# Whole graph-layer kernel: node projection tables, a pipelined edge loop with gathers and windows, duplicate-free scatter-add into four accumulators, final layer norm

A Trainium2 kernel in raw Bass, reviewed for correctness before it was run.

## The reference

~~~python
import numpy as np
import jax
import jax.numpy as jnp
def _softmax(x, axis=-1):
    return jax.nn.softmax(x, axis=axis)
def _gelu(x):
    return jax.nn.gelu(x, approximate=True)
def _silu(x):
    return jax.nn.silu(x)
def _sigmoid(x):
    return jax.nn.sigmoid(x)
def _layernorm(x, axis=-1, eps=1e-05):
    m = jnp.mean(x, axis=axis, keepdims=True)
    v = jnp.var(x, axis=axis, keepdims=True)
    return (x - m) / jnp.sqrt(v + eps)
def _scatter_add(tgt, idx, src, axis=0):
    return tgt.at[idx].add(src)
def _segment_sum(src, seg, n):
    return jax.ops.segment_sum(src, seg, n)
kernel_name = 'mk_gnn_resnorm_d1_gnn_r8_1a9384'
def setup_inputs(seed: int=0):
    np.random.seed(seed)
    _w = jnp.asarray
    def _rec_inputs():
        import jax
        import jax.numpy as jnp
        _gk = jax.random.key(seed)
        x = -0.0006008 + 1.001 * jax.random.normal(jax.random.fold_in(_gk, 1), (6250, 128), jnp.float32)
        _s = jax.random.randint(jax.random.fold_in(_gk, 2), (50000,), 0, 6250, jnp.int32)
        _d = jax.random.randint(jax.random.fold_in(_gk, 3), (50000,), 0, 6250, jnp.int32)
        _loop = jnp.arange(6250, dtype=jnp.int32)
        src = jnp.concatenate([_s, _d, _loop])
        dst = jnp.concatenate([_d, _s, _loop])
        _o = jnp.argsort(dst, stable=True)
        src = src[_o]
        dst = dst[_o]
        edge_attr_128 = 0.000167468 + 1.0002 * jax.random.normal(jax.random.fold_in(_gk, 11), (106250, 128), jnp.float32)
        return (x, src, dst, edge_attr_128)
    x, src, dst, edge_attr_128 = _rec_inputs()
    def _L0_gnn_setup():
        import jax, jax.numpy as jnp
        import numpy as np
        N_NODES = 2500
        N_EDGES = 40000
        D = 128
        LN_EPS = 1e-05
        key = jax.random.key(seed)
        k1, k2, k3, k4 = jax.random.split(key, 4)
        x = jax.random.normal(k1, (N_NODES, D), dtype=jnp.float32)
        edge_index = jax.random.randint(k2, (2, N_EDGES), 0, N_NODES, dtype=jnp.int64)
        edge_attr = jax.random.normal(k3, (N_EDGES, D), dtype=jnp.float32)
        W = jax.random.normal(k4, (3 * D, D), dtype=jnp.float32) / np.sqrt(3 * D)
        b = jnp.zeros((D,), dtype=jnp.float32)
        gamma = jnp.ones((D,), dtype=jnp.float32)
        beta = jnp.zeros((D,), dtype=jnp.float32)
        return {'x': x, 'edge_index': edge_index, 'edge_attr': edge_attr, 'W': W, 'b': b, 'gamma': gamma, 'beta': beta}
    _L0_gnn_all = _L0_gnn_setup()
    _L0_gnn_in = {k: v for k, v in _L0_gnn_all.items() if k in ('W', 'b', 'gamma', 'beta')}
    del _L0_gnn_all
    return {'x': x, 'src': src, 'dst': dst, 'edge_attr_128': edge_attr_128, 'L0_gnn_W': _L0_gnn_in['W'], 'L0_gnn_b': _L0_gnn_in['b'], 'L0_gnn_gamma': _L0_gnn_in['gamma'], 'L0_gnn_beta': _L0_gnn_in['beta']}
def reference(x, src, dst, edge_attr_128, L0_gnn_W, L0_gnn_b, L0_gnn_gamma, L0_gnn_beta):
    import jax
    import jax.numpy as jnp
    def _L0_gnn_ref(x, edge_index, edge_attr, W, b, gamma, beta):
        import jax, jax.numpy as jnp
        import numpy as np
        N_NODES = 2500
        N_EDGES = 40000
        D = 128
        LN_EPS = 1e-05
        row, col = (edge_index[0], edge_index[1])
        msg_in = jnp.concatenate([x[row], x[col], edge_attr], axis=-1)
        h = msg_in @ W + b
        mu = jnp.mean(h, axis=-1, keepdims=True)
        var = jnp.mean(jnp.square(h - mu), axis=-1, keepdims=True)
        h = (h - mu) * jax.lax.rsqrt(var + LN_EPS) * gamma + beta
        msg = jax.nn.relu(h)
        out = jax.ops.segment_sum(msg, row, num_segments=x.shape[0])
        return out
    edge_index = jnp.stack([src, dst])
    x = _layernorm(x + _L0_gnn_ref(x, edge_index, edge_attr_128, L0_gnn_W, L0_gnn_b, L0_gnn_gamma, L0_gnn_beta), axis=-1)
    return x
_drawn_inputs = setup_inputs
def setup_inputs(seed=0):
    import zlib
    import numpy as np
    out = dict(_drawn_inputs(seed))
    spreads = {'L0_gnn_b': (0.0, 0.1), 'L0_gnn_gamma': (1.0, 0.2), 'L0_gnn_beta': (0.0, 0.1)}
    factors = {}
    for name, (base, spread) in spreads.items():
        noise = np.random.default_rng([zlib.crc32(name.encode()), seed]).standard_normal(out[name].shape)
        drawn = base * np.exp(spread * noise) if base else spread * noise
        out[name] = jnp.asarray(drawn.astype(out[name].dtype))
    for name, factor in factors.items():
        out[name] = (out[name] * factor).astype(out[name].dtype)
    return out
~~~

## The kernel

A first version; none has passed the check yet.

The kernel folds the mean of the message layer norm into the weights, so edge messages need only a sum of squares. It projects all nodes once into two DRAM tables. It then walks the edges in groups of 512, fetching source rows by indirect DMA and destination rows through a 128-row window selected by a one-hot matmul. Equal sources inside a 128-edge tile are summed by an equality matmul, and one representative per source is scatter-added into one of four accumulators. The accumulators, the first seeded with `x`, are then summed and normalised.

~~~python
from contextlib import ExitStack
import concourse.bass as bass
from concourse import mybir
ALU = mybir.AluOpType
ACT = mybir.ActivationFunctionType
AX = mybir.AxisListType
F32 = mybir.dt.float32
BF16 = mybir.dt.bfloat16
I32 = mybir.dt.int32
P = 128
D = 128
TILES = 4
GROUP = TILES * P
EPS = 1e-5
ACCS = TILES
C_ID, C_POW, C_THR, C_IOTA, C_DUMP, C_END = 0, P, P + 2, P + 4, P + 5, P + 6
def shapes(nodes, edges):
    rows = -(-nodes // P)
    pairs = -(-edges // (2 * GROUP))
    return rows, pairs
def constants(nodes):
    import numpy as np
    c = np.zeros((P, C_END), np.float32)
    c[:, C_ID:C_ID + P] = np.eye(P)
    p = np.arange(P)
    low = p < P // 2
    c[:, C_POW] = np.where(low, 4.0 ** (p - 32.0), 0)
    c[:, C_POW + 1] = np.where(low, 0, 4.0 ** (p - 96.0))
    c[:, C_THR] = np.where(low, 2 * 4.0 ** (p - 32.0), 3e38)
    c[:, C_THR + 1] = np.where(low, 2.0 ** -100, 2 * 4.0 ** (p - 96.0))
    c[:, C_IOTA] = p
    c[:, C_DUMP] = shapes(nodes, P)[0] * P + p
    return c
def gnn_kernel(nc, x, src, dst, edge, W, b, gamma, beta, consts, out):
    N, E = x.shape[0], edge.shape[0]
    R, PAIRS = shapes(N, E)
    NPAD = P * R
    AROWS = NPAD + P
    WIN_MAX = NPAD - P
    FULLP, LASTR = N // R, N % R
    LASTE = E - (PAIRS - 1) * 2 * GROUP
    TAIL = LASTE - GROUP
    assert 0 < TAIL <= GROUP and PAIRS > 2 and PAIRS <= P
    RW = R * D
    HALF = 112
    xa_rows = nc.dram_tensor("xa_rows", [NPAD, D], F32, kind="Internal").ap()
    xb_rows = nc.dram_tensor("xb_rows", [NPAD, D], F32, kind="Internal").ap()
    acc = [nc.dram_tensor(f"acc{k}", [AROWS, D], F32, kind="Internal").ap() for k in range(ACCS)]
    with ExitStack() as ctx:
        def sb(name, shape, dt=F32):
            return ctx.enter_context(nc.sbuf_tensor(name, shape, dt))
        def ps(name, shape, dt=F32):
            return ctx.enter_context(nc.psum_tensor(name, shape, dt))
        def sem(name):
            return ctx.enter_context(nc.semaphore(name))
        big = sb("big", [P, ACCS, AROWS])
        con = sb("con", [P, C_END])
        ident_h = sb("ident_h", [P, P], BF16)
        ones = sb("ones", [P, P])
        w = sb("w", [P, 3, D])
        wmean = sb("wmean", [P, 4])
        bias2 = sb("bias2", [P, 2, D])
        gamma_b = sb("gamma_b", [P, D])
        beta_b = sb("beta_b", [P, D])
        eps = sb("eps", [P, 1])
        ids_i = sb("ids_i", [P, 2, 2 * GROUP], I32)
        ids_f = sb("ids_f", [P, 2, 2 * GROUP])
        low_i = sb("low_i", [P, 2, 2 * GROUP], I32)
        low_h = sb("low_h", [P, 2, 2 * GROUP], BF16)
        high_h = sb("high_h", [P, 2, 2 * GROUP], BF16)
        src_f = sb("src_f", [P, PAIRS, 2, TILES])
        src_i = sb("src_i", [P, PAIRS, 2, TILES], I32)
        dst_i = sb("dst_i", [P, PAIRS, 2, TILES], I32)
        to_dump = sb("to_dump", [P, PAIRS, 2, TILES])
        span = sb("span", [P, 4, 2])
        diag = sb("diag", [P, 3, 2, P])
        win_f = sb("win_f", [P, PAIRS, 2])
        win_i = sb("win_i", [P, 2, 2, PAIRS], I32)
        x_now = sb("x_now", [P, 2, D])
        xT = sb("xT", [P, 2, P])
        ea = sb("ea", [P, 2, TILES, D])
        eaT = sb("eaT", [P, 2, TILES, P])
        window = sb("window", [P, 2, D])
        same = sb("same", [P, 2, TILES, P])
        hot = sb("hot", [P, 2, TILES, P])
        gat = sb("gat", [P, 2, TILES, D])
        squared = sb("squared", [P, 2, TILES, D], BF16)
        squares = sb("squares", [P, 2, TILES])
        std = sb("std", [P, 2, TILES])
        rstd = sb("rstd", [P, 2, TILES])
        msg = sb("msg", [P, 2, TILES, D])
        summed = sb("summed", [P, 2, TILES, D])
        over = sb("over", [P, TILES, 2])
        dup = sb("dup", [P, TILES])
        shift = sb("shift", [P, TILES])
        src_now = [sb(f"src_now{s}", [P, TILES], I32) for s in range(2)]
        dst_now = [sb(f"dst_now{s}", [P, TILES], I32) for s in range(2)]
        row_now = [sb(f"row_now{s}", [P, TILES], I32) for s in range(2)]
        mean = sb("mean", [P, R])
        var = sb("var", [P, R])
        sdev = sb("sdev", [P, R])
        rdev = sb("rdev", [P, R])
        pT = ps("pT", [P, TILES, P])
        pS = ps("pS", [P, GROUP])
        pD = ps("pD", [P, GROUP])
        pH = [ps(f"pH{s}", [P, TILES, D]) for s in range(2)]
        pM = ps("pM", [P, TILES, D])
        pW = ps("pW", [P, TILES, 2])
        ident = con[:, C_ID:C_ID + P]
        x_sb = big[:, 0, :]
        zeros = big[:, 3, :]
        con_in = sem("con_in")
        small_in = sem("small_in")
        x_in = sem("x_in")
        ids_in = sem("ids_in")
        pads_set = sem("pads_set")
        dve_step = sem("dve_step")
        prep_ready = sem("prep_ready")
        prep_pe = sem("prep_pe")
        windows_ready = sem("windows_ready")
        x_placed = sem("x_placed")
        x_turned = sem("x_turned")
        xT_copied = sem("xT_copied")
        node_done = sem("node_done")
        node_kept = sem("node_kept")
        tables_out = sem("tables_out")
        acc_set = sem("acc_set")
        ea_in = [sem(f"ea_in{s}") for s in range(2)]
        window_in = [sem(f"window_in{s}") for s in range(2)]
        gat_in = [sem(f"gat_in{s}") for s in range(2)]
        outside_in = [sem(f"outside_in{s}") for s in range(2)]
        acc_added = [sem(f"acc_added{k}") for k in range(ACCS)]
        gather_go = sem("gather_go")
        scatter_go = sem("scatter_go")
        ids_ready = sem("ids_ready")
        ea_turned = sem("ea_turned")
        eaT_copied = sem("eaT_copied")
        src_spread = sem("src_spread")
        dst_spread = sem("dst_spread")
        same_built = sem("same_built")
        hot_built = sem("hot_built")
        weighed = sem("weighed")
        over_found = sem("over_found")
        dup_found = sem("dup_found")
        shift_found = sem("shift_found")
        rows_ready = sem("rows_ready")
        h_ready = sem("h_ready")
        squares_done = sem("squares_done")
        std_ready = sem("std_ready")
        rstd_ready = sem("rstd_ready")
        scaled = sem("scaled")
        z_ready = sem("z_ready")
        msg_ready = sem("msg_ready")
        combined = sem("combined")
        summed_ready = sem("summed_ready")
        CH = 7
        assert R % CH == 0
        CHUNKS = R // CH
        back_in = [sem(f"back_in{c}") for c in range(CHUNKS)]
        half_sum = sem("half_sum")
        centred = sem("centred")
        fin_squares = sem("fin_squares")
        fin_var = sem("fin_var")
        fin_std = sem("fin_std")
        fin_done = sem("fin_done")
        stored = sem("stored")
        def wait(eng, s, value):
            if not isinstance(value, int) or value > 0:
                eng.wait_ge(s, value)
        def run_pairs(eng, step):
            for s in range(2):
                step(0, s)
            with eng.Fori(1, PAIRS - 1) as q:
                for s in range(2):
                    step(q, s)
            for s in range(2):
                step(PAIRS - 1, s)
        def after(q, s):
            if s == 0:
                return q, 1
            if isinstance(q, int) and q == PAIRS - 1:
                return None
            return q + 1, 0
        def node_steps(eng, step):
            step(0, 0)
            step(1, 1)
            with eng.Fori(1, R // 2) as i:
                step(2 * i, 0)
                step(2 * i + 1, 1)
            if R % 2:
                step(R - 1, 0)
        block = ctx.enter_context(nc.Block())
        @block.sync
        def _(sp):
            sp.dma_start(con[:], consts).then_inc(con_in, 16)
            sp.dma_start(w[:], W.rearrange("(c k) n -> k c n", k=P)).then_inc(small_in, 16)
            for row, to in ((b, bias2[:, 0, :]), (gamma, gamma_b[:]), (beta, beta_b[:])):
                sp.dma_start(to, row.rearrange("(a d) -> a d", a=1).to_broadcast([P, D])).then_inc(small_in, 16)
            wait(sp, pads_set, 1)
            for a, z in ((0, HALF), (HALF, FULLP)):
                sp.dma_start(x_sb[a:z, 0:RW], x[a * R:z * R, :].rearrange("(p j) d -> p (j d)", j=R)).then_inc(x_in, 16)
            sp.dma_start(x_sb[FULLP:FULLP + 1, 0:LASTR * D],
                         x[FULLP * R:N, :].rearrange("(p j) d -> p (j d)", p=1)).then_inc(x_in, 16)
            wait(sp, pads_set, 2)
            full = PAIRS - 1
            for n, ids in enumerate((src, dst)):
                for a, z in ((0, full // 16 * 16), (full // 16 * 16, full)):
                    sp.dma_start(ids_i[a:z, n, :], ids[a * 2 * GROUP:z * 2 * GROUP].rearrange("(p e) -> p e", e=2 * GROUP)
                                 ).then_inc(ids_in, 16)
                sp.dma_start(ids_i[full:full + 1, n, 0:LASTE],
                             ids[full * 2 * GROUP:E].rearrange("(p e) -> p e", p=1)).then_inc(ids_in, 16)
            sp.dma_start(acc[0][0:N, :], x).then_inc(acc_set, 16)
            wait(sp, pads_set, 3)
            sp.dma_start(acc[0][N:AROWS, :].rearrange("(p j) d -> p (j d)", j=2),
                         zeros[0:(AROWS - N) // 2, 0:2 * D]).then_inc(acc_set, 16)
            for k in range(1, ACCS):
                sp.dma_start(acc[k].rearrange("(p j) d -> p (j d)", p=P), zeros).then_inc(acc_set, 16)
            wait(sp, node_kept, R)
            for n, t in enumerate((xa_rows, xb_rows)):
                sp.dma_start(t.rearrange("(p j) d -> p (j d)", p=P), big[:, 1 + n, 0:RW]).then_inc(tables_out, 16)
            wait(sp, tables_out, 32)
            wait(sp, windows_ready, 1)
            def step(q, s):
                g = 2 * q + s
                wait(sp, ea_turned, g - 1)
                if isinstance(q, int) and g == 2 * PAIRS - 1:
                    at, pt = g * GROUP, TAIL // TILES
                    sp.dma_start(ea[0:pt, s, :, :], edge[at:at + pt * TILES, :].rearrange("(p k) d -> p k d", k=TILES)
                                 ).then_inc(ea_in[s], 16)
                    if TAIL % TILES:
                        sp.dma_start(ea[pt:pt + 1, s, 0:TAIL % TILES, :],
                                     edge[at + pt * TILES:E, :].rearrange("(p k) d -> p k d", p=1)).then_inc(ea_in[s], 16)
                else:
                    sp.dma_start(ea[:, s, :, :], edge[bass.ds(g * GROUP, GROUP), :].rearrange("(p k) d -> p k d", k=TILES)
                                 ).then_inc(ea_in[s], 16)
                wait(sp, h_ready, g - 1)
                start = sp.value_load(win_i[0:1, 0, s, bass.ds(q, 1)], min_val=0, max_val=WIN_MAX)
                sp.dma_start(window[:, s, :], xb_rows[bass.ds(start, P), :]).then_inc(window_in[s], 16)
            run_pairs(sp, step)
            for k in range(ACCS):
                wait(sp, acc_added[k], 16 * 2 * PAIRS)
            for c in range(CHUNKS):
                for k in range(ACCS):
                    sp.dma_start(big[:, k, c * CH * D:(c + 1) * CH * D],
                                 acc[k][0:NPAD, :].rearrange("(p j) d -> p j d", p=P)[:, c * CH:(c + 1) * CH, :]
                                 .rearrange("p j d -> p (j d)")).then_inc(back_in[c], 16)
            n = 0
            for c in range(CHUNKS):
                wait(sp, fin_done, c + 1)
                j0, j1 = c * CH, (c + 1) * CH
                head = out[0:FULLP * R, :].rearrange("(p j) d -> p j d", j=R)
                for a, z in ((0, HALF), (HALF, FULLP)):
                    sp.dma_start(head[a:z, j0:j1, :], big[a:z, 0, j0 * D:j1 * D].rearrange("p (j d) -> p j d", d=D)
                                 ).then_inc(stored, 16)
                    n += 1
                if j0 < LASTR:
                    m = min(j1, LASTR)
                    sp.dma_start(out[FULLP * R + j0:FULLP * R + m, :].rearrange("(p j) d -> p j d", p=1),
                                 big[FULLP:FULLP + 1, 0, j0 * D:m * D].rearrange("p (j d) -> p j d", d=D)).then_inc(stored, 16)
                    n += 1
            wait(sp, stored, 16 * n)
        @block.gpsimd
        def _(pool):
            pool.memset(x_sb, 0.0).then_inc(pads_set, 1)
            pool.memset(ids_i[:, 0, :], NPAD - 1)
            pool.memset(ids_i[:, 1, :], N - 1).then_inc(pads_set, 1)
            pool.memset(zeros, 0.0).then_inc(pads_set, 1)
            def place(j, slot):
                wait(pool, x_turned, j - 1)
                pool.tensor_copy(x_now[:, slot, :], x_sb[:, bass.ds(j * D, D)]).then_inc(x_placed, 1)
            wait(pool, x_in, 16 * 3)
            node_steps(pool, place)
            wait(pool, tables_out, 32)
            def gather(q, s):
                g = 2 * q + s
                wait(pool, ids_ready, g + 1)
                wait(pool, h_ready, g - 1)
                pool.sem_inc(gather_go, 1)
                for k in range(TILES):
                    pool.indirect_dma_start(gat[:, s, k, :], None, xa_rows,
                                            bass.IndirectOffsetOnAxis(ap=src_now[s][:, k:k + 1], axis=0)
                                            ).then_inc(gat_in[s], 16)
                outside = pool.value_load(win_i[0:1, 1, s, bass.ds(q, 1)], min_val=0, max_val=1)
                with pool.If(outside):
                    wait(pool, gat_in[s], 16 * TILES * (q + 1))
                    pool.sem_inc(gather_go, 1)
                    for k in range(TILES):
                        pool.indirect_dma_start(gat[:, s, k, :], None, xb_rows,
                                                bass.IndirectOffsetOnAxis(ap=dst_now[s][:, k:k + 1], axis=0),
                                                compute_op=ALU.add).then_inc(outside_in[s], 16)
                with pool.Else():
                    pool.sem_inc(outside_in[s], 16 * TILES)
            def scatter(q, s):
                g = 2 * q + s
                wait(pool, rows_ready, g + 1)
                wait(pool, summed_ready, g + 1)
                for k in range(TILES):
                    wait(pool, acc_added[k], 16 * g)
                    pool.sem_inc(scatter_go, 1)
                    pool.indirect_dma_start(acc[k], bass.IndirectOffsetOnAxis(ap=row_now[s][:, k:k + 1], axis=0),
                                            summed[:, s, k, :], None, compute_op=ALU.add).then_inc(acc_added[k], 16)
            def step(q, s):
                nxt = after(q, s)
                if nxt:
                    gather(*nxt)
                scatter(q, s)
            gather(0, 0)
            wait(pool, acc_set, 16 * (ACCS + 1))
            run_pairs(pool, step)
            for c in range(CHUNKS):
                wait(pool, back_in[c], 16 * ACCS)
                pool.tensor_tensor(big[:, 2, c * CH * D:(c + 1) * CH * D], big[:, 2, c * CH * D:(c + 1) * CH * D],
                                   big[:, 3, c * CH * D:(c + 1) * CH * D], ALU.add).then_inc(half_sum, 1)
        @block.vector
        def _(dve):
            count = [0]
            def link(ins):
                count[0] += 1
                ins.then_inc(dve_step, 1)
                dve.wait_ge(dve_step, count[0])
            dve.memset(ones[:], 1.0)
            dve.memset(eps[:], EPS)
            link(dve.memset(bias2[:, 1, :], 0.0))
            wait(dve, small_in, 64)
            for c in range(3):
                dve.tensor_reduce(wmean[:, c:c + 1], w[:, c, :], AX.X, ALU.add)
            link(dve.tensor_reduce(wmean[:, 3:4], bias2[:, 0, :], AX.X, ALU.add))
            link(dve.tensor_scalar(wmean[:], wmean[:], 1.0 / D, None, ALU.mult))
            for c in range(3):
                dve.tensor_scalar(w[:, c, :], w[:, c, :], wmean[:, c:c + 1], None, ALU.subtract)
            link(dve.tensor_scalar(bias2[:, 0, :], bias2[:, 0, :], wmean[:, 3:4], None, ALU.subtract))
            wait(dve, con_in, 16)
            link(dve.tensor_copy(ident_h[:], ident))
            dve.nop().then_inc(prep_ready, 1)
            wait(dve, ids_in, 16 * 6)
            dve.tensor_copy(ids_f[:], ids_i[:])
            link(dve.tensor_scalar(low_i[:], ids_i[:], P - 1, None, ALU.bitwise_and))
            dve.tensor_copy(low_h[:], low_i[:])
            link(dve.tensor_tensor(high_h[:], ids_i[:], low_i[:], ALU.subtract))
            df = ids_f[:, 1, :].rearrange("p (s e) -> p s e", s=2)
            dve.tensor_reduce(span[:, 0, :], df, AX.X, ALU.min)
            link(dve.tensor_reduce(span[:, 1, :], df, AX.X, ALU.max))
            link(dve.tensor_scalar(span[:, 2, :], span[:, 0, :], float(WIN_MAX), None, ALU.min))
            link(dve.tensor_tensor(span[:, 3, :], span[:, 1, :], span[:, 2, :], ALU.subtract))
            link(dve.tensor_scalar(span[:, 3, :], span[:, 3, :], float(P), None, ALU.is_ge))
            link(dve.scalar_tensor_tensor(span[:, 1, :], span[:, 3, :], -4.0 * NPAD, span[:, 2, :], ALU.mult, ALU.add))
            for n, at in enumerate((1, 2, 3)):
                for s in range(2):
                    ins = dve.tensor_scalar(diag[:, n, s, :], ident, span[:, at, s:s + 1], None, ALU.mult)
            link(ins)
            dve.nop().then_inc(prep_ready, 1)
            for n in range(2):
                for s in range(2):
                    dve.wait_ge(prep_pe, 2 * n + s + 1)
                    got = pH[s][:, :, 0:PAIRS].rearrange("p k q -> p q k")
                    if n == 0:
                        dve.tensor_copy(src_f[:, :, s, :], got)
                        link(dve.tensor_copy(src_i[:, :, s, :], got))
                    else:
                        link(dve.tensor_copy(dst_i[:, :, s, :], got))
                    dve.nop().then_inc(prep_ready, 1)
            link(dve.tensor_scalar(to_dump[:], src_f[:], -1.0, con[:, C_DUMP:C_DUMP + 1], ALU.mult, ALU.add))
            dve.wait_ge(prep_pe, 5)
            spread = pM[:, 0:2, 0:PAIRS].rearrange("p s q -> p q s")
            link(dve.tensor_scalar(win_f[:], spread, con[:, C_IOTA:C_IOTA + 1], None, ALU.add))
            link(dve.tensor_copy(win_i[:, 0, :, :], pM[:, 2:4, 0:PAIRS]))
            link(dve.tensor_copy(win_i[:, 1, :, :], pT[:, 0:2, 0:PAIRS]))
            dve.nop().then_inc(windows_ready, 1)
            dve.nop().then_inc(prep_ready, 1)
            def keep(j, slot):
                wait(dve, node_done, j + 1)
                dve.tensor_tensor(big[:, 1:3, bass.ds(j * D, D)], (pS, pD)[slot][:, 0:2 * D].rearrange("p (a d) -> p a d", a=2),
                                  bias2[:], ALU.add).then_inc(node_kept, 1)
            node_steps(dve, keep)
            def ids(q, s):
                g = 2 * q + s
                wait(dve, gat_in[s], 16 * TILES * q)
                wait(dve, outside_in[s], 16 * TILES * q)
                dve.tensor_copy(src_now[s][:], src_i[:, bass.ds(q, 1), s, :].rearrange("p a k -> p (a k)"))
                dve.tensor_copy(dst_now[s][:], dst_i[:, bass.ds(q, 1), s, :].rearrange("p a k -> p (a k)")
                                ).then_inc(ids_ready, 1)
            def build(q, s):
                g = 2 * q + s
                wait(dve, src_spread, g + 1)
                wait(dve, combined, g - 1)
                dve.tensor_tensor(same[:, s, :, :], pS[:].rearrange("p (j k) -> p k j", k=TILES),
                                  src_f[:, bass.ds(q, 1), s, :].rearrange("p a k -> p (a k)").unsqueeze(2)
                                  .to_broadcast([P, TILES, P]), ALU.is_equal).then_inc(same_built, 1)
                wait(dve, dst_spread, g + 1)
                wait(dve, h_ready, g - 1)
                dve.tensor_scalar(hot[:, s, :, :], pD[:].rearrange("p (j k) -> p k j", k=TILES),
                                  win_f[:, bass.ds(q, 1), s], None, ALU.is_equal).then_inc(hot_built, 1)
            def scale(q, s):
                g = 2 * q + s
                wait(dve, std_ready, g + 1)
                dve.reciprocal(rstd[:, s, :], std[:, s, :]).then_inc(rstd_ready, 1)
                wait(dve, rstd_ready, g + 1)
                for k in range(TILES):
                    ins = dve.scalar_tensor_tensor(pH[s][:, k, :], pH[s][:, k, :], rstd[:, s, k:k + 1], gamma_b[:],
                                                   ALU.mult, ALU.mult)
                ins.then_inc(scaled, 1)
                wait(dve, scaled, g + 1)
                dve.tensor_tensor(pH[s][:], pH[s][:], beta_b[:].unsqueeze(1).to_broadcast([P, TILES, D]), ALU.add
                                  ).then_inc(z_ready, 1)
            def rows(q, s):
                g = 2 * q + s
                wait(dve, weighed, g + 1)
                dve.tensor_tensor(over[:], pW[:], con[:, C_THR:C_THR + 2].unsqueeze(1).to_broadcast([P, TILES, 2]),
                                  ALU.is_ge).then_inc(over_found, 1)
                wait(dve, over_found, g + 1)
                dve.tensor_tensor(dup[:], over[:, :, 0], over[:, :, 1], ALU.max).then_inc(dup_found, 1)
                wait(dve, dup_found, g + 1)
                dve.tensor_tensor(shift[:], dup[:], to_dump[:, bass.ds(q, 1), s, :].rearrange("p a k -> p (a k)"),
                                  ALU.mult).then_inc(shift_found, 1)
                wait(dve, shift_found, g + 1)
                for k in range(ACCS):
                    wait(dve, acc_added[k], 16 * (g - 1))
                dve.tensor_tensor(row_now[s][:], shift[:], src_f[:, bass.ds(q, 1), s, :].rearrange("p a k -> p (a k)"),
                                  ALU.add).then_inc(rows_ready, 1)
            def step(q, s):
                nxt = after(q, s)
                nn = after(*nxt) if nxt else None
                scale(q, s)
                if nn:
                    ids(*nn)
                if nxt:
                    build(*nxt)
                    rows(*nxt)
            ids(0, 0)
            ids(0, 1)
            build(0, 0)
            rows(0, 0)
            run_pairs(dve, step)
            for c in range(CHUNKS):
                at = slice(c * CH * D, (c + 1) * CH * D)
                js = slice(c * CH, (c + 1) * CH)
                total = big[:, 0, at]
                total3 = total.rearrange("p (j d) -> p j d", d=D)
                wait(dve, back_in[c], 16 * ACCS)
                link(dve.tensor_tensor(total, total, big[:, 1, at], ALU.add))
                wait(dve, half_sum, c + 1)
                link(dve.tensor_tensor(total, total, big[:, 2, at], ALU.add))
                link(dve.tensor_reduce(mean[:, js], total3, AX.X, ALU.add))
                link(dve.tensor_scalar(mean[:, js], mean[:, js], 1.0 / D, None, ALU.mult))
                dve.tensor_tensor(total3, total3, mean[:, js].unsqueeze(2).to_broadcast([P, CH, D]), ALU.subtract
                                  ).then_inc(centred, 1)
                wait(dve, fin_squares, c + 1)
                dve.tensor_reduce(var[:, js], big[:, 1, at].rearrange("p (j d) -> p j d", d=D), AX.X, ALU.add
                                  ).then_inc(fin_var, 1)
                wait(dve, fin_std, c + 1)
                link(dve.reciprocal(rdev[:, js], sdev[:, js]))
                dve.tensor_tensor(total3, total3, rdev[:, js].unsqueeze(2).to_broadcast([P, CH, D]), ALU.mult
                                  ).then_inc(fin_done, 1)
        @block.scalar
        def _(act):
            def xT_copy(j, slot):
                wait(act, x_turned, j + 1)
                wait(act, node_done, j - 1)
                act.copy(xT[:, slot, :], pH[slot][:, 0, :]).then_inc(xT_copied, 1)
            node_steps(act, xT_copy)
            def eaT_copy(q, s):
                g = 2 * q + s
                wait(act, ea_turned, g + 1)
                wait(act, h_ready, g - 1)
                act.copy(eaT[:, s, :, :], pT[:]).then_inc(eaT_copied, 1)
            def step(q, s):
                g = 2 * q + s
                nxt = after(q, s)
                wait(act, h_ready, g + 1)
                for k in range(TILES):
                    ins = act.activation(squared[:, s, k, :], pH[s][:, k, :], ACT.Square, accum_out=squares[:, s, k:k + 1])
                ins.then_inc(squares_done, 1)
                wait(act, squares_done, g + 1)
                act.activation(std[:, s, :], squares[:, s, :], ACT.Sqrt, bias=eps[:], scale=1.0 / D).then_inc(std_ready, 1)
                if nxt:
                    eaT_copy(*nxt)
                wait(act, z_ready, g + 1)
                wait(act, combined, g - 1)
                act.activation(msg[:, s, :, :], pH[s][:], ACT.Relu).then_inc(msg_ready, 1)
                wait(act, combined, g + 1)
                for k in range(ACCS):
                    wait(act, acc_added[k], 16 * (g - 1))
                act.copy(summed[:, s, :, :], pM[:]).then_inc(summed_ready, 1)
            eaT_copy(0, 0)
            run_pairs(act, step)
            for c in range(CHUNKS):
                at = slice(c * CH * D, (c + 1) * CH * D)
                js = slice(c * CH, (c + 1) * CH)
                wait(act, centred, c + 1)
                act.activation(big[:, 1, at], big[:, 0, at], ACT.Square).then_inc(fin_squares, 1)
                wait(act, fin_var, c + 1)
                act.activation(sdev[:, js], var[:, js], ACT.Sqrt, bias=eps[:], scale=1.0 / D).then_inc(fin_std, 1)
        @block.tensor
        def _(pe):
            pe.wait_ge(prep_ready, 2)
            for n in range(2):
                for s in range(2):
                    if n:
                        pe.wait_ge(prep_ready, 3 + s)
                    for k in range(TILES):
                        ids = ids_f[0:PAIRS, n, s * GROUP:(s + 1) * GROUP].rearrange("q (p k) -> q k p", k=TILES)
                        ins = pe.transpose(pH[s][:, k, 0:PAIRS], ids[:, k, :], ident[0:PAIRS, 0:PAIRS])
                    ins.then_inc(prep_pe, 1)
            for n in range(3):
                for s in range(2):
                    to = (pM[:, 2 * n + s, 0:PAIRS] if n < 2 else pT[:, s, 0:PAIRS])
                    ins = pe.matmul(to, ones[0:PAIRS, :], diag[0:PAIRS, n, s, 0:PAIRS], start=True, stop=True)
            ins.then_inc(prep_pe, 1)
            pe.wait_ge(prep_ready, 7)
            def turn_x(j, slot):
                wait(pe, xT_copied, j - 1)
                wait(pe, x_placed, j + 1)
                pe.transpose(pH[slot][:, 0, :], x_now[:, slot, :], ident).then_inc(x_turned, 1)
            def node(j, slot):
                wait(pe, xT_copied, j + 1)
                wait(pe, node_kept, j - 1)
                pe.matmul((pS, pD)[slot][:, 0:2 * D], xT[:, slot, :], w[:, 0:2, :].rearrange("p a d -> p (a d)"),
                          start=True, stop=True).then_inc(node_done, 1)
            def node_step(j, slot):
                if not (isinstance(j, int) and j == R - 1):
                    turn_x(j + 1, 1 - slot)
                node(j, slot)
            turn_x(0, 0)
            node_steps(pe, node_step)
            def front(q, s):
                g = 2 * q + s
                tail = isinstance(q, int) and g == 2 * PAIRS - 1 and TAIL % TILES
                wait(pe, ea_in[s], 16 * (q + 2) if tail else 16 * (q + 1))
                wait(pe, eaT_copied, g)
                if isinstance(q, int) and g == 0:
                    wait(pe, xT_copied, R)
                    wait(pe, node_kept, R)
                for k in range(TILES):
                    ins = pe.transpose(pT[:, k, :], ea[:, s, k, :], ident)
                ins.then_inc(ea_turned, 1)
                for n, (to, used, ready) in enumerate(((pS, same_built, src_spread), (pD, hot_built, dst_spread))):
                    wait(pe, used, g)
                    pick = ident_h[0:PAIRS, bass.ds(q, 1)].to_broadcast([PAIRS, P])
                    pe.matmul(to[:], pick, high_h[0:PAIRS, n, s * GROUP:(s + 1) * GROUP], start=True, stop=False)
                    pe.matmul(to[:], pick, low_h[0:PAIRS, n, s * GROUP:(s + 1) * GROUP], start=False, stop=True
                              ).then_inc(ready, 1)
            def weigh(q, s):
                g = 2 * q + s
                wait(pe, same_built, g + 1)
                wait(pe, over_found, g)
                for k in range(TILES):
                    ins = pe.matmul(pW[:, k, :], same[:, s, k, :], con[:, C_POW:C_POW + 2], start=True, stop=True)
                ins.then_inc(weighed, 1)
            def products(q, s):
                g = 2 * q + s
                wait(pe, eaT_copied, g + 1)
                wait(pe, hot_built, g + 1)
                wait(pe, window_in[s], 16 * (q + 1))
                wait(pe, msg_ready, g - 1)
                wait(pe, gat_in[s], 16 * TILES * (q + 1))
                wait(pe, outside_in[s], 16 * TILES * (q + 1))
                for k in range(TILES):
                    pe.matmul(pH[s][:, k, :], eaT[:, s, k, :], w[:, 2, :], start=True, stop=False)
                    pe.matmul(pH[s][:, k, :], hot[:, s, k, :], window[:, s, :], start=False, stop=False)
                    ins = pe.matmul(pH[s][:, k, :], ident, gat[:, s, k, :], start=False, stop=True)
                ins.then_inc(h_ready, 1)
            def combine(q, s):
                g = 2 * q + s
                wait(pe, msg_ready, g + 1)
                wait(pe, summed_ready, g)
                for k in range(TILES):
                    ins = pe.matmul(pM[:, k, :], same[:, s, k, :], msg[:, s, k, :], start=True, stop=True)
                ins.then_inc(combined, 1)
            def step(q, s):
                nxt = after(q, s)
                products(q, s)
                if nxt:
                    front(*nxt)
                combine(q, s)
                if nxt:
                    weigh(*nxt)
            front(0, 0)
            weigh(0, 0)
            run_pairs(pe, step)
def kernel(x, src, dst, edge_attr_128, L0_gnn_W, L0_gnn_b, L0_gnn_gamma, L0_gnn_beta):
    import numpy as _np
    import concourse.bacc as _bacc
    from concourse import mybir as _mybir
    from concourse.bass_utils import run_bass_kernel_spmd as _run
    named = {"x": x, "src": src, "dst": dst, "edge_attr": edge_attr_128, "W": L0_gnn_W, "b": L0_gnn_b,
             "gamma": L0_gnn_gamma, "beta": L0_gnn_beta, "consts": constants(x.shape[0])}
    nc = _bacc.Bacc("TRN2", target_bir_lowering=False, num_devices=1)
    arrays, args = {}, []
    for name, a in named.items():
        a = _np.ascontiguousarray(a)
        arrays[f"in_{name}"] = a
        args.append(nc.dram_tensor(f"in_{name}", a.shape, _mybir.dt.from_np(a.dtype), kind="ExternalInput").ap())
    args.append(nc.dram_tensor("out_0", x.shape, _mybir.dt.float32, kind="ExternalOutput").ap())
    gnn_kernel(nc, *args)
    r = _run(nc, [arrays], core_ids=[0])
    return r.results[0]["out_0"]
~~~

## The check

The check is the build for the chip, then a run in the instruction-level simulator with its race detector on. The run must end, and the outputs must be finite and agree with the reference within bounds. The ways it can end:

A. it passes
B. a data race: two accesses to the same memory (SBUF, PSUM or DRAM) that nothing orders, a PSUM bank conflict among them
C. a semaphore race: a wait that different increments can meet, or an increment or clear that is not ordered with a wait and can change what the wait sees
D. deadlock or hang: instructions wait on each other for ever, whether the build finds the cycle, the simulator stops, or the run times out
E. NaN or inf turns up in an output or on the way
F. wrong values: finite, but they differ from the reference by more than the check allows
G. a read of memory that was never written or still holds another tile's data, or an access out of bounds
H. the build refuses the kernel: no space, an operand or instruction that the hardware rules do not allow, or a check of the builder such as low-precision accumulation
I. the chip stops the program with an error

## The review, before the run

Sizes: N=6250 and E=106250 give R=49, PAIRS=104, 208 groups, NPAD=6272, AROWS=6400, FULLP=127, LASTR=27, TAIL=266. SBUF comes to about 194,000 bytes per partition, of which `big` is 102,400. PSUM needs seven banks. Both fit.

**Indirect DMA.** `gat[s]` is rewritten after `wait(pool, h_ready, g - 1)`, so products(g-2) has read it. `src_now` and `dst_now` change only after `gat_in` and `outside_in` reach 64·q. Each `acc[k]` is serialised by `wait(pool, acc_added[k], 16 * g)`. `summed` and `row_now` wait for 16·(g-1), which only scatters 0..g-2 can supply.

`outside_in` has two kinds of increment, four DMAs or `sem_inc(outside_in[s], 16 * TILES)`. Both give 64 per trip, and the next trip starts only after the PE has consumed this one. With about 17 edges per node, a group spans roughly 30 nodes, so the Else branch is expected throughout.

**PSUM.**
- `pT`: front(g) waits `eaT_copied` g.
- `pS`, `pD`: `same_built` g and `hot_built` g; the first use also waits `node_kept` R.
- `pH[s]`: Square, then scale (`std_ready`), then Relu (`z_ready`), then products(g+2) (`msg_ready` g+1).
- `pM`: `summed_ready` g. `pW`: `over_found` g.

No two engines meet in one bank. The three matmuls for each k form a closed group, so the bank-wide bit clearing that the Trainium skill's PSUM page describes harms no open sum. Preparation is ordered by `prep_ready` 2, 3, 4, 7 against `prep_pe` 1 to 5.

**SBUF.** `same[s]` waits `combined` g-1, and weigh(g-2) precedes combine(g-2) on the PE. `hot`, `eaT` and `window` wait `h_ready` g-1. `ea` waits `ea_turned` g-1. `msg` waits `combined` g-1. Dependent vector operations use `link` or their own semaphore; `squares` is read after `squares_done`. In the node phase, `x_now`, `xT`, `pH` and `pS`/`pD` each wait for their use two steps earlier.

**Counts.** `small_in` 64, `x_in` 48, `ids_in` 96, `acc_set` 80 and `tables_out` 32 match their DMAs. The last group issues two edge loads, total 16·105, matching `16 * (q + 2)`. The loop hands group 206 over with a register q; 207 is reached with an integer, so the tail test fires. Stores number 18, as waited.

**Deadlock.** rows(g+1) needs scatter(g-1), which needs combine(g-1) and the copy in the previous ACT step. weigh(g+1) follows combine(g), which needs scale(g) but not rows(g+1). No cycle appears at the first, middle or last trip.

**Uninitialised data.** `x_sb` and the ids are filled before partial loads. Tail rows of `ea` hold finite group 205 data. Padding edges have source 6271, which is never stored. Columns 6272 to 6399 of `big[:, 1:3]` are never read. Accumulators are fully set, including dump rows.

**Values.** Ids split into a multiple of 128 up to 6144 and a rest up to 127, both exact in bf16. The duplicate weights keep one representative: the highest high-half member if any, else the highest low one. A sum without a higher member is below 4/3·4^p, and with one it exceeds 4·4^p, so the threshold 2·4^p is safe. Duplicates go to NPAD+p, unique within a DMA. Start is at most 6144, so the window ends at 6271. The window base is pushed negative when the span reaches 128, so the one-hot is zero there. W blocks 0, 1, 2 match src, dst and edge.

**Finish.** Chunks are disjoint. `big[:, 1, at]` is overwritten by Square only after `centred`, and stores wait for `fin_done`.

Least trust goes to the gather: the register `If`/`Else`, the accumulating indirect load and the 64-count `sem_inc` are operand and builder questions that reading cannot fully close. The integer immediate of `bitwise_and` and the stride-zero stationary `pick` come next.

Chances: A 0.60, B 0.08, C 0.05, D 0.04, E 0.02, F 0.05, G 0.03, H 0.12, I 0.01.

Forecast: A

## The result

The version passed the check.

## Why

The run ended clean under the race detector, and the values agreed. No version with a part left out is shown, so the causes below rest on reading the code, and each broken variant is not run.

**Scatter-add.** Each `acc[k]` has at most one accumulating DMA in flight, because `wait(pool, acc_added[k], 16 * g)` stands before the DMA of group g. `summed` and `row_now` have two slots, and their writers wait for `16 * (g - 1)`. Only the DMAs of groups 0 to g-2 can supply that, because the DMA of group g-1 is not issued before the same count. Without the Pool wait, two read-modify-writes of one row could overlap, and early increments of the later DMA could fill the count for the earlier one.

**Repeated sources.** The Trainium skill's "DMA: Bandwidth & Descriptors" page asks for unique destination indices within one scatter. `over` marks each edge that has a later member, and `to_dump` moves it to row 6272 + p, one row per partition. Low and high halves use separate power columns, with exponents from 4^-32 to 4^31, so nothing overflows. A threshold of 1·4^p instead of 2·4^p would mark every edge as a duplicate, since its own weight reaches it.

**Gather.** `wait(pool, h_ready, g - 1)` holds `gat[s]` until products(g-2) has read it. The PE waits for the full `16 * TILES * (q + 1)` on both `gat_in` and `outside_in`. The `Else` branch adds the same 64 as four DMAs would, so the counts agree on either path. A smaller increment there would leave the PE waiting for ever.

**PSUM banks.** `pH[s]` passes from PE to ACT (`h_ready`), to DVE (`std_ready`), to ACT (`z_ready`) and back to PE (`msg_ready` at g-1). The three matmuls of each k run consecutively, so the next `start=True` finds no open sum in that bank. Issuing all first products before the second ones would let later starts clear the bits of earlier columns, and their next product would overwrite instead of add.

**Preparation.** `prep_ready` is raised by `dve.nop()`, which alone does not show that earlier vector work has finished. It is sound because each such `nop` follows a `link`, which waits on `dve_step` for the operation itself, or another such `nop`. A `link` names one operation: of the six `diag` writes the last alone is linked, and the counts 2, 3, 4 and 7 mean finished data because the vector engine also finishes in order the unlinked operations issued before a linked one.

**Last group.** 266 edges are 66 rows of four and one row of two, so two loads add 32. The total is 16·105, which `16 * (q + 2)` waits for. The peeled last pair gives an integer q, so the tail test fires. Keeping the ordinary count would let the PE read `ea` after only one load's worth of increments.

**Not settled.** Destinations are sorted and average 17 edges per node, so a group of 512 should span about 30 nodes. The `If(outside)` branch, with its accumulating gather and negative window base, was accepted by the build, but nothing shown says that it was executed. `gather_go` and `scatter_go` are raised and never waited on in this code, so no ordering above depends on them.

## On a chip

The pass does not show the timing or the accuracy of a chip run. The Trainium skill's "ScalarE: Activation LUTs" page gives `Sqrt` a loose generation budget, though its measured error in [1,2) is small, and both normalisations use `Sqrt`. Whether the fp32 transposes and matmuls that carry ids, window starts and 4^p weights behave on a chip as they do in the simulator rests on nothing shown.

## The review in hindsight

The forecast was right. The deciding steps were the count checks across the pipeline: `16 * (g - 1)` "which only scatters 0..g-2 can supply", 64 per trip on either path of the branch, and 16·105 for the last edge load. The duplicate threshold was closed with numbers (4/3·4^p against 4·4^p) rather than taken on trust.

It placed least trust in operand and builder questions: the register `If`/`Else`, the accumulating indirect load and the 64-count `sem_inc`, and next the integer immediate of `bitwise_and` and the stride-zero `pick`. The pass settles that the build accepted all of them. It does not show the body of the `If` at work, and the review's remark that the `Else` branch is "expected throughout" is the reason.

One gap is real but small. The review matched "`prep_ready` 2, 3, 4, 7 against `prep_pe` 1 to 5" by value, without saying why an increment on a `nop` is a completion signal there. The `link` ahead of these `nop`s, with the vector engine's in-order queue for the unlinked operations, is what makes those counts mean anything.

## What to carry to other kernels

When several DMAs share one semaphore, check that a waited total can be supplied only by the DMAs it is meant for, and that a later DMA cannot be issued before that total is reached. When a branch replaces DMAs by a plain increment, add up both paths per trip. For an increment on a `nop`, look for a wait on the real producer just before it, and ask what orders any producer that the wait does not name. For a scatter-add, show that the indices within each DMA are unique.
